# A change to a kernel

A Trainium2 kernel in Tile for eight cores. Each change is traced through the code before it is run; then its result is given, and at the end why.

## The inputs

From the reference program:

~~~python
kernel_name = 'mk_adj_resnorm_d4_adj_256_89f9fb'
~~~

The reference program's inputs, by name, type and shape, before any split over the cores:

~~~text
x: bfloat16 [16, 1024, 256]
adj: bfloat16 [16, 1024, 1024]
L0_gnn_W_q: bfloat16 [256, 256]
L0_gnn_W_k: bfloat16 [256, 256]
L0_gnn_W_v: bfloat16 [256, 256]
L0_gnn_W_e: bfloat16 [8, 1]
L0_gnn_W_o: bfloat16 [256, 256]
L1_gnn_gamma: bfloat16 [256]
L1_gnn_beta: bfloat16 [256]
L1_gnn_W_self: bfloat16 [256, 256]
L1_gnn_W_neigh: bfloat16 [256, 256]
L2_gnn_W_rel: bfloat16 [256, 256]
L2_gnn_b_rel: bfloat16 [256]
L2_gnn_W_root: bfloat16 [256, 256]
L2_gnn_ln_gamma: bfloat16 [256]
L2_gnn_ln_beta: bfloat16 [256]
L3_gnn_eps: bfloat16 [1]
L3_gnn_W1: bfloat16 [256, 512]
L3_gnn_b1: bfloat16 [512]
L3_gnn_W2: bfloat16 [512, 256]
L3_gnn_b2: bfloat16 [256]
~~~

## The kernel

This version passes the check below.

~~~python
from collections import deque
from contextlib import ExitStack
import concourse.bass as bass
from concourse import mybir
from concourse.masks import make_identity
BF = mybir.dt.bfloat16
F32 = mybir.dt.float32
I32 = mybir.dt.int32
ACT = mybir.ActivationFunctionType
ALU = mybir.AluOpType
PSUM = bass.MemoryType.PSUM
BIG = 1e30
EPS = 1e-5
NB, T, D, H, HD = 2, 8, 256, 8, 32
IB = 256
DVE_HEADS = ((3,), (1, 3))
def input_shard_spec():
    ax = ("core_a", "core_b", "hbm")
    return {"x": (ax, None, None), "adj": (ax, None, None)}
def kernel(tc, ins, outs):
    with ExitStack() as es:
        _body(tc, tc.nc, ins, outs, es)
def _body(tc, nc, ins, outs, es):
    nc.scalar.preload_act_table_set("natural_log_exp_and_others")
    const = es.enter_context(tc.tile_pool(name="const", bufs=1))
    sb = es.enter_context(tc.tile_pool(name="sb", bufs=2))
    small = es.enter_context(tc.tile_pool(name="small", bufs=4))
    ps_ = es.enter_context(tc.tile_pool(name="ps", bufs=1, space=PSUM))
    def bank(shape, dt, tag="mm"):
        return ps_.tile(shape, dt, name=tag, tag=tag, bufs={"sc": 5, "mm": 2, "acc": 1}[tag])
    xnat = [const.tile([128, T, D], BF, name=f"x0_{b}") for b in range(NB)]
    nat = {}
    def load_x(b):
        nc.sync.dma_start(out=xnat[b][:], in_=ins["x"][b].rearrange("(p t) f -> p t f", t=T))
    def load_adj(b, c):
        nat[b, c] = sb.tile([128, 2, 1024], BF, name="nat", tag="nat", bufs=3)
        nc.sync.dma_start(out=nat[b, c][:], in_=ins["adj"][b].rearrange("(p t) j -> p t j", t=T)[:, 2 * c : 2 * c + 2, :])
    def load_w(name, kt, cols, eng):
        w = const.tile([128, kt, cols], BF, name="w_" + name)
        eng.dma_start(out=w[:], in_=ins[name].rearrange("(k p) o -> p k o", p=128))
        return w
    load_x(0)
    wk, wq, wv = (load_w("L0_gnn_W_" + c, 2, D, nc.scalar) for c in "kqv")
    load_adj(0, 0)
    we_b = const.tile([128, H], BF, name="we_b")
    nc.gpsimd.dma_start(out=we_b[:], in_=ins["L0_gnn_W_e"].rearrange("h o -> (o h)").partition_broadcast(128))
    ident = const.tile([128, 128], BF, name="ident")
    make_identity(nc, ident[:])
    load_adj(0, 1)
    wo = load_w("L0_gnn_W_o", 2, D, nc.sync)
    load_adj(0, 2)
    load_adj(0, 3)
    ones = const.tile([128, 1], BF, name="ones")
    nc.vector.memset(ones[:], 1.0)
    eps_t = const.tile([128, 1], F32, name="eps_t")
    nc.vector.memset(eps_t[:], EPS)
    vx = [const.tile([128, T, H, HD + 1], BF, name=f"vx{b}") for b in range(NB)]
    for b in range(NB):
        nc.gpsimd.memset(vx[b][:, :, :, HD : HD + 1], 1.0)
    wef = const.tile([128, H], F32, name="wef")
    neg = const.tile([128, H], F32, name="neg")
    sgn = const.tile([128, H], F32, name="sgn")
    negi = const.tile([1, H], I32, name="negi")
    diag = const.tile([128, H, 128], BF, name="diag")
    nc.vector.tensor_copy(out=wef[:], in_=we_b[:])
    nc.vector.tensor_scalar(out=neg[:], in0=wef[:], scalar1=0.0, scalar2=None, op0=ALU.is_lt)
    nc.vector.tensor_copy(out=negi[:], in_=neg[0:1, :])
    nc.vector.tensor_scalar(out=sgn[:], in0=neg[:], scalar1=-2.0, scalar2=1.0, op0=ALU.mult, op1=ALU.add)
    nc.vector.tensor_tensor(out=wef[:], in0=wef[:], in1=sgn[:], op=ALU.mult)
    nc.vector.tensor_scalar(out=wef[:], in0=wef[:], scalar1=1e-20, scalar2=None, op0=ALU.max)
    nc.vector.tensor_tensor(out=wef[:], in0=wef[:], in1=sgn[:], op=ALU.mult)
    wT = {}
    def w_transpose(nm, w, eng):
        ps = bank([128, 2, D], BF, "sc")
        for kt in range(2):
            for ot in range(2):
                nc.tensor.transpose(ps[:, kt, ot * 128 : (ot + 1) * 128], w[:, ot, kt * 128 : (kt + 1) * 128], ident[:])
        wT[nm] = const.tile([128, 2, D], BF, name=f"wT{nm}")
        eng(out=wT[nm][:], in_=ps[:])
    adjT = [const.tile([128, T, 1024], BF, name=f"adjT{b}") for b in range(NB)]
    qT = [const.tile([128, 2, 1024], BF, name=f"qT{b}") for b in range(NB)]
    kT = [const.tile([128, 2, 1024], BF, name=f"kT{b}") for b in range(NB)]
    s_in = [const.tile([128, T], F32, name=f"s_in{b}") for b in range(NB)]
    s_out = [const.tile([128, T], F32, name=f"s_out{b}") for b in range(NB)]
    apn = {}
    xT = [None] * NB
    def cp(e, out, in_):
        (nc.scalar.copy if e == "A" else nc.vector.tensor_copy)(out=out, in_=in_)
    def x_transpose(b, tag, e):
        xT[b] = sb.tile([128, 2, 1024], BF, name="xT", tag="xT", bufs=1)
        for f in range(2):
            ps = bank([128, 1024], BF, tag)
            for t in range(T):
                nc.tensor.transpose(ps[:, t * 128 : (t + 1) * 128], xnat[b][:, t, f * 128 : (f + 1) * 128], ident[:])
            cp(e[f], xT[b][:, f, :], ps[:])
    def proj(b, nm, hg, ih, tag, e):
        dst = (qT if nm == "q" else kT)[b]
        ps = bank([128, 512], F32, tag)
        sl = slice(ih * 512, (ih + 1) * 512)
        for k in range(2):
            nc.tensor.matmul(ps[:], wT[nm][:, k, hg * 128 : (hg + 1) * 128], xT[b][:, k, sl], start=(k == 0), stop=(k == 1))
        if nm == "k":
            cp(e, dst[:, hg, sl], ps[:])
        elif e == "A":
            nc.scalar.mul(out=dst[:, hg, sl], in_=ps[:], mul=HD**-0.5)
        else:
            nc.vector.tensor_scalar(out=dst[:, hg, sl], in0=ps[:], scalar1=HD**-0.5, scalar2=None, op0=ALU.mult)
    def vproj(b, j2, tag, e):
        ps = bank([128, 2, D], F32, tag)
        for u in range(2):
            for k in range(2):
                jt = j2 * 2 + u
                nc.tensor.matmul(ps[:, u, :], xT[b][:, k, jt * 128 : (jt + 1) * 128], wT["v"][:, k, :], start=(k == 0), stop=(k == 1))
        for u in range(2):
            cp(e, vx[b][:, j2 * 2 + u, :, 0:HD], ps[:, u, :].rearrange("p (h d) -> p h d", d=HD))
    def adj_tile(b, c, u, tag, e, pool_an):
        if u == 0:
            apn[b, c] = sb.tile([128, 2, T, IB], BF, name="apn", tag="apn", bufs=2)
        ps = bank([128, T, 128], BF, tag)
        for tj in range(T):
            nc.tensor.transpose(ps[:, tj, :], nat[b, c][:, u, bass.DynSlice(tj, 128, T)], ident[:])
        t = 2 * c + u
        cs = slice(t * 128, (t + 1) * 128)
        us = slice(u * 128, (u + 1) * 128)
        cp(e, adjT[b][:, :, cs], ps[:])
        m = sb.tile([128, T, 128], BF, name="msk", tag="msk", bufs=2)
        nc.vector.tensor_scalar(out=m[:], in0=adjT[b][:, :, cs], scalar1=0.0, scalar2=-BIG, op0=ALU.is_equal, op1=ALU.mult)
        nc.vector.tensor_tensor(out=apn[b, c][:, 0, :, us], in0=adjT[b][:, :, cs], in1=m[:], op=ALU.add)
        (nc.gpsimd if pool_an else nc.vector).tensor_tensor(out=apn[b, c][:, 1, :, us], in0=adjT[b][:, :, cs], in1=m[:], op=ALU.subtract)
    def degrees(b, c):
        ps = bank([128, T + 2], F32, "mm")
        n = 0
        for tj in range(T):
            for u in range(2):
                nc.tensor.matmul(ps[:, tj : tj + 1], nat[b, c][:, u, bass.DynSlice(tj, 128, T)], ones[:], start=(n == 0), stop=False, skip_group_check=True)
                n += 1
        for u in range(2):
            for jt in range(T):
                nc.tensor.matmul(ps[:, T + u : T + u + 1], adjT[b][:, jt, (2 * c + u) * 128 : (2 * c + u + 1) * 128], ones[:], start=False, stop=(n == 31), skip_group_check=True)
                n += 1
        if c == 0:
            nc.vector.tensor_copy(out=s_out[b][:], in_=ps[:, 0:T])
        else:
            nc.vector.tensor_tensor(out=s_out[b][:], in0=ps[:, 0:T], in1=s_out[b][:], op=ALU.add)
        inv_sqrt(s_in[b][:, 2 * c : 2 * c + 2], ps[:, T : T + 2], 1.0, 2)
    def inv_sqrt(dst, src, sg, n):
        z = small.tile([128, n], F32, name="z", tag=f"z{n}")
        nc.vector.tensor_scalar(out=z[:], in0=src, scalar1=0.0, scalar2=None, op0=ALU.is_equal)
        nc.vector.tensor_tensor(out=dst, in0=src, in1=z[:], op=ALU.add)
        nc.scalar.activation(out=dst, in_=dst, func=ACT.Ln)
        nc.scalar.activation(out=dst, in_=dst, func=ACT.Exp, scale=-0.5)
        nc.vector.tensor_scalar(out=z[:], in0=z[:], scalar1=-sg, scalar2=sg, op0=ALU.mult, op1=ALU.add)
        nc.vector.tensor_tensor(out=dst, in0=dst, in1=z[:], op=ALU.mult)
    att = {}
    rs = [const.tile([128, 4, 2, 2, 4], F32, name=f"rs{b}") for b in range(NB)]
    def attention(b):
        pend = []
        def av(ib, hg, jp, ps, acc):
            for r in range(4):
                for u in range(2):
                    for it in range(2):
                        first = jp == 0 and u == 0 and r == 0 and it == 0
                        last = jp == 3 and u == 1 and r == 3 and it == 1
                        nc.tensor.matmul(acc[:, it, r, :], ps[r][:, u, it * 128 : (it + 1) * 128], vx[b][:, jp * 2 + u, hg * 4 + r, :],
                                         start=first, stop=last, skip_group_check=True)
            if jp == 3:
                w = rs[b][:, ib, hg, :, :]
                nc.vector.reciprocal(out=w, in_=acc[:, :, :, HD])
                nc.vector.tensor_tensor(out=att[b, ib][:, :, hg * 128 : (hg + 1) * 128].rearrange("p t (h d) -> p t h d", d=HD),
                                        in0=acc[:, :, :, 0:HD], in1=w.unsqueeze(3).to_broadcast([128, 2, 4, HD]), op=ALU.mult)
        for ib in range(4):
            isl = slice(ib * IB, (ib + 1) * IB)
            att[b, ib] = sb.tile([128, 2, D], BF, name="att", tag="att", bufs=3)
            for hg in range(2):
                acc = None
                for jp in range(4):
                    j0 = jp * 2
                    sc = [bank([128, 2, IB], F32, "sc") for _ in range(4)]
                    for u in range(2):
                        for r in range(4):
                            nc.tensor.matmul(sc[r][:, u, :], kT[b][32 * r : 32 * r + 32, hg, (j0 + u) * 128 : (j0 + u + 1) * 128],
                                             qT[b][32 * r : 32 * r + 32, hg, isl], start=(u == 0), stop=False, tile_position=(32 * r, 0), skip_group_check=True)
                    ps = []
                    for r in range(4):
                        h = hg * 4 + r
                        if r in DVE_HEADS[b]:
                            nc.vector.scalar_tensor_tensor(out=sc[r][:], in0=apn[b, ib][:, bass.ds(sel_dve[h], 1), j0 : j0 + 2, :].rearrange("p o j i -> p (o j) i"),
                                                           scalar=wef[:, h : h + 1], in1=sc[r][:], op0=ALU.mult, op1=ALU.add)
                        else:
                            nc.tensor.matmul(sc[r][:], diag[:, h, :], apn[b, ib][:, bass.ds(sel_pe[h], 1), j0 : j0 + 2, :].rearrange("p o j i -> p (o j) i"),
                                             start=False, stop=True, skip_group_check=True)
                    for r in range(4):
                        p = sb.tile([128, 2, IB], BF, name="P", tag="P", bufs=6)
                        nc.scalar.activation(out=p[:], in_=sc[r][:], func=ACT.Exp)
                        ps.append(p)
                    if pend:
                        av(*pend.pop())
                    if jp == 0:
                        acc = bank([128, 2, 4, HD + 1], F32, "acc")
                    pend.append((ib, hg, jp, ps, acc))
                    yield
            if ib == 3:
                av(*pend.pop())
                yield
    def ln(y, xo, xh=None, act=True):
        st = small.tile([128, 2, 6], F32, name="st", tag="st")
        mv = small.tile([128, 2, 2], F32, name="mv", tag="mv")
        rstd = small.tile([128, 2], F32, name="rstd", tag="rstd")
        nmr = small.tile([128, 2], F32, name="nmr", tag="nmr")
        for u in range(2):
            nc.vector.bn_stats(out=st[:, u, :], in_=y[:, u, :])
            nc.vector.bn_aggr(out=mv[:, u, :], in_=st[:, u, :])
        nc.scalar.activation(out=rstd[:], in_=mv[:, :, 1], func=ACT.Ln, bias=eps_t[:])
        nc.scalar.activation(out=rstd[:], in_=rstd[:], func=ACT.Exp, scale=-0.5)
        nc.vector.scalar_tensor_tensor(out=nmr[:], in0=mv[:, :, 0], scalar=-1.0, in1=rstd[:], op0=ALU.mult, op1=ALU.mult)
        for u in range(2):
            if act:
                nc.scalar.activation(out=xo[:, u, :], in_=y[:, u, :], func=ACT.Identity, scale=rstd[:, u : u + 1], bias=nmr[:, u : u + 1])
            else:
                nc.vector.tensor_scalar(out=xo[:, u, :], in0=y[:, u, :], scalar1=rstd[:, u : u + 1], scalar2=nmr[:, u : u + 1], op0=ALU.mult, op1=ALU.add)
        if xh is not None:
            r2 = small.tile([128, 2], F32, name="r2", tag="r2")
            nc.vector.tensor_tensor(out=r2[:], in0=rstd[:], in1=rstd[:], op=ALU.mult)
            nc.vector.tensor_tensor(out=r2[:], in0=r2[:], in1=mv[:, :, 1], op=ALU.mult)
            nc.scalar.activation(out=r2[:], in_=r2[:], func=ACT.Ln, bias=eps_t[:])
            nc.scalar.activation(out=r2[:], in_=r2[:], func=ACT.Exp, scale=-0.5)
            for u in range(2):
                nc.vector.tensor_scalar(out=xh[:, u, :], in0=xo[:, u, :], scalar1=r2[:, u : u + 1], scalar2=None, op0=ALU.mult)
    class Lazy(dict):
        def __init__(self, tag, shape, bufs):
            self.tag, self.shape, self.bufs = tag, shape, bufs
        def __missing__(self, b):
            self[b] = sb.tile(self.shape, BF, name=self.tag, tag=self.tag, bufs=self.bufs)
            return self[b]
    x1 = x2 = x3 = xo4 = Lazy("xs", [128, T, D], 2)
    hT = [Lazy("hT", [128, 2, 1024], 2)] * 2
    us = [Lazy("us", [128, T, D], 3) for _ in range(2)]
    W = {}
    def tsl(c):
        return slice(2 * c, 2 * c + 2)
    def to_T(b, l, c, src, g, be):
        ps = bank([128, 2, 256], BF)
        for f in range(2):
            for u in range(2):
                nc.tensor.transpose(ps[:, f, u * 128 : (u + 1) * 128], src[:, u, f * 128 : (f + 1) * 128], ident[:])
        for f in range(2):
            nc.vector.tensor_scalar(out=hT[l][b][:, f, c * 256 : (c + 1) * 256], in0=ps[:, f, :], scalar1=g[:, f : f + 1], scalar2=be[:, f : f + 1], op0=ALU.mult, op1=ALU.add)
    def post(b, c):
        ps = bank([128, 2, 256], BF)
        for f in range(2):
            for u in range(2):
                nc.tensor.transpose(ps[:, f, u * 128 : (u + 1) * 128], att[b, c][:, u, f * 128 : (f + 1) * 128], ident[:])
        aT = sb.tile([128, 2, 256], BF, name="aT", tag="aT")
        nc.vector.tensor_copy(out=aT[:], in_=ps[:])
        yield
        ps = bank([128, 2, D], F32)
        for u in range(2):
            for k in range(2):
                nc.tensor.matmul(ps[:, u, :], aT[:, k, u * 128 : (u + 1) * 128], wT["o"][:, k, :], start=(k == 0), stop=(k == 1))
        y = sb.tile([128, 2, D], F32, name="y", tag="y", bufs=2)
        nc.vector.tensor_tensor(out=y[:], in0=ps[:], in1=xnat[b][:, tsl(c), :], op=ALU.add)
        xh = sb.tile([128, 2, D], BF, name="xh", tag="xh", bufs=3)
        ln(y, x1[b][:, tsl(c), :], xh)
        yield
        to_T(b, 0, c, xh, W["g1"], W["be1"])
        yield
        ps = bank([128, 2, D], F32)
        for u in range(2):
            for k in range(2):
                t = 2 * c + u
                nc.tensor.matmul(ps[:, u, :], hT[0][b][:, k, t * 128 : (t + 1) * 128], W["wn"][:, k, :], start=(k == 0), stop=(k == 1))
        for u in range(2):
            t = 2 * c + u
            nc.vector.tensor_scalar(out=us[0][b][:, t, :], in0=ps[:, u, :], scalar1=s_in[b][:, t : t + 1], scalar2=None, op0=ALU.mult)
        yield
    def layer1(b):
        inv_sqrt(s_out[b][:], s_out[b][:], -1.0, T)
        for c in range(4):
            w = sb.tile([128, 2, D], F32, name="w", tag="w", bufs=2)
            ps = bank([128, 2, D], F32)
            for u in range(2):
                t = 2 * c + u
                for k in range(2):
                    nc.tensor.matmul(ps[:, u, :], hT[0][b][:, k, t * 128 : (t + 1) * 128], W["wsum"][:, k, :], start=(k == 0), stop=(k == 1))
            nc.scalar.copy(out=w[:], in_=ps[:])
            yield
            ps = bank([128, 2, D], F32)
            for u in range(2):
                t = 2 * c + u
                for jt in range(T):
                    nc.tensor.matmul(ps[:, u, :], adjT[b][:, jt, t * 128 : (t + 1) * 128], us[0][b][:, jt, :], start=(jt == 0), stop=(jt == T - 1))
                yield
            for u in range(2):
                t = 2 * c + u
                nc.vector.scalar_tensor_tensor(out=w[:, u, :], in0=ps[:, u, :], scalar=s_out[b][:, t : t + 1], in1=w[:, u, :], op0=ALU.mult, op1=ALU.add)
            a = sb.tile([128, 2, D], F32, name="a", tag="a", bufs=2)
            nc.scalar.activation(out=a[:], in_=w[:], func=ACT.Abs)
            nc.scalar.activation(out=a[:], in_=a[:], func=ACT.Exp, scale=-1.0)
            nc.scalar.activation(out=a[:], in_=a[:], func=ACT.Ln, bias=1.0)
            nc.vector.scalar_tensor_tensor(out=w[:], in0=w[:], scalar=0.0, in1=x1[b][:, tsl(c), :], op0=ALU.max, op1=ALU.add)
            y = sb.tile([128, 2, D], F32, name="y", tag="y", bufs=2)
            nc.vector.tensor_tensor(out=y[:], in0=w[:], in1=a[:], op=ALU.add)
            xh = sb.tile([128, 2, D], BF, name="xh", tag="xh", bufs=3)
            ln(y, x2[b][:, tsl(c), :], xh)
            yield
            to_T(b, 1, c, xh, W["g2"], W["be2"])
            yield
            ps = bank([128, 2, D], F32)
            for u in range(2):
                t = 2 * c + u
                for k in range(2):
                    nc.tensor.matmul(ps[:, u, :], hT[1][b][:, k, t * 128 : (t + 1) * 128], W["wrel"][:, k, :], start=(k == 0), stop=(k == 1))
            nc.scalar.copy(out=us[1][b][:, tsl(c), :], in_=ps[:])
            yield
    def layer2(b):
        for c in range(4):
            xx = sb.tile([128, 2, D], BF, name="xx", tag="xx", bufs=2)
            nc.gpsimd.tensor_tensor(out=xx[:], in0=x2[b][:, tsl(c), :], in1=x2[b][:, tsl(c), :], op=ALU.add)
            ps = bank([128, 2, D], F32)
            for u in range(2):
                t = 2 * c + u
                nc.tensor.matmul(ps[:, u, :], one_row[:], W["brel"][:], start=True, stop=False)
                for k in range(2):
                    nc.tensor.matmul(ps[:, u, :], hT[1][b][:, k, t * 128 : (t + 1) * 128], W["wroot"][:, k, :], start=False, stop=False)
                for jt in range(T):
                    nc.tensor.matmul(ps[:, u, :], adjT[b][:, jt, t * 128 : (t + 1) * 128], us[1][b][:, jt, :], start=False, stop=(jt == T - 1))
                yield
            y = sb.tile([128, 2, D], F32, name="y", tag="y", bufs=2)
            nc.vector.scalar_tensor_tensor(out=y[:], in0=ps[:], scalar=0.0, in1=xx[:], op0=ALU.max, op1=ALU.add)
            ln(y, x3[b][:, tsl(c), :])
            yield
    def layer3(b):
        h3 = sb.tile([128, 2, 1024], BF, name="h3", tag="xT", bufs=1)
        hid = {}
        def agg(ih, f):
            ps = bank([128, 512], F32)
            for jt in range(T):
                nc.tensor.matmul(ps[:], x3[b][:, jt, f * 128 : (f + 1) * 128], adjT[b][:, jt, ih * 512 : (ih + 1) * 512], start=(jt == 0), stop=False)
            for u in range(4):
                nc.tensor.matmul(ps[:, u * 128 : (u + 1) * 128], x3[b][:, ih * 4 + u, f * 128 : (f + 1) * 128], W["eident"][:], start=False, stop=(u == 3))
            cp("AD"[f], h3[:, f, ih * 512 : (ih + 1) * 512], ps[:])
        def hidden(ih, m):
            if m == 0:
                hid[ih] = sb.tile([128, 4, 512], BF, name="hid", tag="hid", bufs=1)
            isl = slice(ih * 512, (ih + 1) * 512)
            ps = bank([128, 512], F32)
            for k in range(2):
                nc.tensor.matmul(ps[:], W["w1"][:, k, m * 128 : (m + 1) * 128], h3[:, k, isl], start=(k == 0), stop=(k == 1))
            if m % 2 == 0:
                nc.scalar.activation(out=hid[ih][:, m, :], in_=ps[:], func=ACT.Relu, bias=W["b1"][:, m : m + 1])
            else:
                nc.vector.tensor_scalar(out=hid[ih][:, m, :], in0=ps[:], scalar1=W["b1"][:, m : m + 1], scalar2=0.0, op0=ALU.add, op1=ALU.max)
        def final(c):
            xb = sb.tile([128, 2, D], F32, name="xb", tag="xb", bufs=2)
            nc.gpsimd.tensor_tensor(out=xb[:], in0=x3[b][:, tsl(c), :], in1=W["b2"][:].unsqueeze(1).to_broadcast([128, 2, D]), op=ALU.add)
            ps = bank([128, 2, D], F32)
            for u in range(2):
                t = 2 * c + u
                for m in range(4):
                    nc.tensor.matmul(ps[:, u, :], hid[c // 2][:, m, (t % 4) * 128 : (t % 4 + 1) * 128], W["w2"][:, m, :], start=(m == 0), stop=(m == 3))
            y = sb.tile([128, 2, D], F32, name="y", tag="y", bufs=2)
            nc.vector.tensor_tensor(out=y[:], in0=ps[:], in1=xb[:], op=ALU.add)
            ln(y, xo4[b][:, tsl(c), :])
        for args in ((0, 0), (0, 1), (1, 0)):
            agg(*args)
            yield
        for m in range(4):
            hidden(0, m)
            yield
        agg(1, 1)
        yield
        for c in range(2):
            final(c)
            yield
        gather(b, 0)
        for m in range(4):
            hidden(1, m)
            yield
        for c in range(2, 4):
            final(c)
            yield
        gather(b, 1)
        yield
    dst = outs[0].rearrange("(r b) (p t) f -> b p r (t f)", b=NB, t=T)
    def gather(b, hf):
        ev = sb.tile([128, 8, 4 * D], BF, name="ev", tag="ev", bufs=1)
        with tc.collective(replica_groups=[list(range(8))], shared_outs=[ev[:]], sems=1) as cc:
            (recv,) = cc.sems
            n = cc.remote_dma_broadcast_einops(ev[:], xo4[b][:, hf * 4 : hf * 4 + 4, :].rearrange("p t f -> p (t f)"), remote_sem=recv, repeat="R p f -> S p R f")
            cc.wait_inc(recv, n, acquire=[ev[:]])
        for q in range(2):
            nc.sync.dma_start(out=dst[b][:, 4 * q : 4 * q + 4, hf * 4 * D : (hf + 1) * 4 * D], in_=ev[:, 4 * q : 4 * q + 4, :])
    x_transpose(0, "sc", "AD")
    w_transpose("k", wk, nc.scalar.copy)
    w_transpose("q", wq, nc.vector.tensor_copy)
    for hg in range(2):
        proj(0, "q", hg, 0, "sc", "D")
        for ih in range(2):
            proj(0, "k", hg, ih, "sc", "A")
    w_transpose("v", wv, nc.scalar.copy)
    for j2 in range(4):
        vproj(0, j2, "sc", "A")
    for u in range(2):
        adj_tile(0, 0, u, "sc", "A", False)
    for h in range(H):
        nc.vector.tensor_scalar(out=diag[:, h, :], in0=ident[:], scalar1=wef[:, h : h + 1], scalar2=None, op0=ALU.mult)
    sel_pe = [nc.tensor.value_load(negi[0:1, h : h + 1], min_val=0, max_val=1) for h in range(H)]
    dve_h = set(DVE_HEADS[0]) | set(DVE_HEADS[1])
    sel_dve = {h: nc.vector.value_load(negi[0:1, h : h + 1], min_val=0, max_val=1) for h in range(H) if h % 4 in dve_h}
    for hg in range(2):
        proj(0, "q", hg, 1, "sc", "D")
    w_transpose("o", wo, nc.vector.tensor_copy)
    one_row = const.tile([128, 128], BF, name="one_row")
    def load_rest():
        load_x(1)
        W["wn"], W["ws"] = load_w("L1_gnn_W_neigh", 2, D, nc.gpsimd), load_w("L1_gnn_W_self", 2, D, nc.gpsimd)
        def load_vec(name, kt):
            v = const.tile([128, kt], BF, name="v_" + name)
            nc.gpsimd.dma_start(out=v[:], in_=ins[name].rearrange("(k p) -> p k", p=128))
            vf = const.tile([128, kt], F32, name="vf_" + name)
            nc.gpsimd.tensor_copy(out=vf[:], in_=v[:])
            return vf
        W["g1"], W["be1"] = load_vec("L1_gnn_gamma", 2), load_vec("L1_gnn_beta", 2)
        W["wsum"] = const.tile([128, 2, D], BF, name="wsum")
        nc.gpsimd.tensor_tensor(out=W["wsum"][:], in0=W["ws"][:], in1=W["wn"][:], op=ALU.add)
        W["wrel"], W["wroot"] = load_w("L2_gnn_W_rel", 2, D, nc.gpsimd), load_w("L2_gnn_W_root", 2, D, nc.gpsimd)
        W["w1"], W["w2"] = load_w("L3_gnn_W1", 2, 512, nc.gpsimd), load_w("L3_gnn_W2", 4, D, nc.gpsimd)
        W["g2"], W["be2"] = load_vec("L2_gnn_ln_gamma", 2), load_vec("L2_gnn_ln_beta", 2)
        W["b1"] = load_vec("L3_gnn_b1", 4)
        W["b2"] = const.tile([128, D], BF, name="b2")
        nc.gpsimd.dma_start(out=W["b2"][:], in_=ins["L3_gnn_b2"][:].partition_broadcast(128))
        W["brel"] = const.tile([128, D], BF, name="brel")
        nc.gpsimd.memset(W["brel"][:], 0.0)
        nc.gpsimd.dma_start(out=W["brel"][0:1, :], in_=ins["L2_gnn_b_rel"][:].unsqueeze(0))
        nc.gpsimd.memset(one_row[:], 0.0)
        nc.gpsimd.memset(one_row[0:1, :], 1.0)
        epsb = const.tile([128, 1], BF, name="epsb")
        nc.gpsimd.dma_start(out=epsb[:], in_=ins["L3_gnn_eps"][:].partition_broadcast(128))
        eps1 = const.tile([128, 1], F32, name="eps1")
        nc.gpsimd.tensor_scalar(out=eps1[:], in0=epsb[:], scalar1=1.0, scalar2=None, op0=ALU.add)
        W["eident"] = const.tile([128, 128], BF, name="eident")
        nc.gpsimd.tensor_scalar(out=W["eident"][:], in0=ident[:], scalar1=eps1[:], scalar2=None, op0=ALU.mult)
    def call(fn, *a):
        fn(*a)
        yield
    def seq(*gens):
        for g in gens:
            yield from g
    def prep_chunk(b, c):
        for u in range(2):
            yield from call(adj_tile, b, c, u, "mm", "D", True)
        yield from call(degrees, b, c)
        if b == 0:
            load_adj(1, c)
    def prep_x1():
        yield from call(x_transpose, 1, "mm", "DD")
        for nm in "kq":
            for hg in range(2):
                for ih in range(2):
                    yield from call(proj, 1, nm, hg, ih, "mm", "D")
        for j2 in range(4):
            yield from call(vproj, 1, j2, "mm", "D")
    queue = deque()
    def background(n):
        while n > 0 and queue:
            try:
                next(queue[0])
                n -= 1
            except StopIteration:
                queue.popleft()
    def run(att_gen, steps, per):
        acc = 0.0
        for _ in range(steps):
            next(att_gen, None)
            acc += per
            background(int(acc))
            acc -= int(acc)
    load_rest()
    a0, a1 = attention(0), attention(1)
    queue.extend([call(degrees, 0, 0), call(load_adj, 1, 0), prep_chunk(0, 1)])
    run(a0, 8, 0.8)
    background(100)
    queue.extend([prep_chunk(0, 2), post(0, 0), prep_x1()])
    run(a0, 8, 1.25)
    queue.extendleft([post(0, 1), prep_chunk(0, 3)])
    queue.append(prep_chunk(1, 0))
    run(a0, 8, 2.0)
    queue.extendleft([post(0, 2)])
    run(a0, 9, 2.0)
    background(100)
    queue.extend([prep_chunk(1, 1), post(0, 3), layer1(0)])
    run(a1, 8, 2.2)
    queue.extendleft([post(1, 0), prep_chunk(1, 2)])
    queue.extend([layer2(0), layer3(0)])
    run(a1, 8, 2.2)
    queue.extendleft([post(1, 1), prep_chunk(1, 3)])
    run(a1, 8, 2.2)
    queue.extendleft([post(1, 2)])
    run(a1, 9, 2.2)
    for _ in seq(post(1, 3), layer1(1), layer2(1), layer3(1)):
        background(1)
    background(1000)
~~~

## The check

Each version is built for the chip and then run in the instruction-level simulator with its race detector on. The run must end, and the outputs must be finite and agree with the reference within bounds. A version can fail by a data race, a semaphore race, a deadlock, NaN or inf, wrong values, a read of memory that it has not written, or a refusal by the build. The simulator fills memory that was never written with NaN and refuses most reads of bytes that still belong to an earlier tile. Tile gives a tile its slot at its first write; tiles of one tag take their slots in the order in which the code first writes them, while other ready work may be reordered; a deadlock over slots is found when the kernel is built.

## Change 1, to the kernel above

~~~diff
--- before.py
+++ after.py
@@ -13,7 +13,7 @@
 EPS = 1e-5
 NB, T, D, H, HD = 2, 8, 256, 8, 32
 IB = 256
-DVE_HEADS = ((3,), (1, 3))
+DVE_HEADS = ((3,), (2, 3))
 def input_shard_spec():
     ax = ("core_a", "core_b", "hbm")
     return {"x": (ax, None, None), "adj": (ax, None, None)}
@@ -154,54 +154,58 @@
     att = {}
     rs = [const.tile([128, 4, 2, 2, 4], F32, name=f"rs{b}") for b in range(NB)]
     def attention(b):
-        pend = []
-        def av(ib, hg, jp, ps, acc):
-            for r in range(4):
+        pend = deque()
+        def av(n):
+            while len(pend) > n:
+                ib, hg, jp, r, p, acc = pend.popleft()
                 for u in range(2):
                     for it in range(2):
                         first = jp == 0 and u == 0 and r == 0 and it == 0
                         last = jp == 3 and u == 1 and r == 3 and it == 1
-                        nc.tensor.matmul(acc[:, it, r, :], ps[r][:, u, it * 128 : (it + 1) * 128], vx[b][:, jp * 2 + u, hg * 4 + r, :],
+                        if first:
+                            acc.append(bank([128, 2, 4, HD + 1], F32, "acc"))
+                        nc.tensor.matmul(acc[0][:, it, r, :], p[:, u, it * 128 : (it + 1) * 128], vx[b][:, jp * 2 + u, hg * 4 + r, :],
                                          start=first, stop=last, skip_group_check=True)
-            if jp == 3:
-                w = rs[b][:, ib, hg, :, :]
-                nc.vector.reciprocal(out=w, in_=acc[:, :, :, HD])
-                nc.vector.tensor_tensor(out=att[b, ib][:, :, hg * 128 : (hg + 1) * 128].rearrange("p t (h d) -> p t h d", d=HD),
-                                        in0=acc[:, :, :, 0:HD], in1=w.unsqueeze(3).to_broadcast([128, 2, 4, HD]), op=ALU.mult)
+                if jp == 3 and r == 3:
+                    w = rs[b][:, ib, hg, :, :]
+                    nc.vector.reciprocal(out=w, in_=acc[0][:, :, :, HD])
+                    nc.vector.tensor_tensor(out=att[b, ib][:, :, hg * 128 : (hg + 1) * 128].rearrange("p t (h d) -> p t h d", d=HD),
+                                            in0=acc[0][:, :, :, 0:HD], in1=w.unsqueeze(3).to_broadcast([128, 2, 4, HD]), op=ALU.mult)
         for ib in range(4):
             isl = slice(ib * IB, (ib + 1) * IB)
             att[b, ib] = sb.tile([128, 2, D], BF, name="att", tag="att", bufs=3)
             for hg in range(2):
-                acc = None
+                acc = []
                 for jp in range(4):
                     j0 = jp * 2
-                    sc = [bank([128, 2, IB], F32, "sc") for _ in range(4)]
+                    lag = len(pend)
+                    sc = [None] * 4
+                    def bias(r, sel):
+                        return apn[b, ib][:, bass.ds(sel[hg * 4 + r], 1), j0 : j0 + 2, :].rearrange("p o j i -> p (o j) i")
+                    for r in range(4):
+                        sc[r] = bank([128, 2, IB], F32, "sc")
+                        if r not in DVE_HEADS[b]:
+                            nc.tensor.matmul(sc[r][:], diag[:, hg * 4 + r, :], bias(r, sel_pe), start=True, stop=False, skip_group_check=True)
+                        if r < 3:
+                            lag -= 1
+                            av(max(lag, 2))
                     for u in range(2):
                         for r in range(4):
                             nc.tensor.matmul(sc[r][:, u, :], kT[b][32 * r : 32 * r + 32, hg, (j0 + u) * 128 : (j0 + u + 1) * 128],
-                                             qT[b][32 * r : 32 * r + 32, hg, isl], start=(u == 0), stop=False, tile_position=(32 * r, 0), skip_group_check=True)
-                    ps = []
+                                             qT[b][32 * r : 32 * r + 32, hg, isl], start=(u == 0 and r in DVE_HEADS[b]), stop=(u == 1),
+                                             tile_position=(32 * r, 0), skip_group_check=True)
+                    av(2)
                     for r in range(4):
                         h = hg * 4 + r
                         if r in DVE_HEADS[b]:
-                            nc.vector.scalar_tensor_tensor(out=sc[r][:], in0=apn[b, ib][:, bass.ds(sel_dve[h], 1), j0 : j0 + 2, :].rearrange("p o j i -> p (o j) i"),
-                                                           scalar=wef[:, h : h + 1], in1=sc[r][:], op0=ALU.mult, op1=ALU.add)
-                        else:
-                            nc.tensor.matmul(sc[r][:], diag[:, h, :], apn[b, ib][:, bass.ds(sel_pe[h], 1), j0 : j0 + 2, :].rearrange("p o j i -> p (o j) i"),
-                                             start=False, stop=True, skip_group_check=True)
+                            nc.vector.scalar_tensor_tensor(out=sc[r][:], in0=bias(r, sel_dve), scalar=wef[:, h : h + 1], in1=sc[r][:], op0=ALU.mult, op1=ALU.add)
                     for r in range(4):
-                        p = sb.tile([128, 2, IB], BF, name="P", tag="P", bufs=6)
+                        p = sb.tile([128, 2, IB], BF, name="P", tag="P", bufs=8)
                         nc.scalar.activation(out=p[:], in_=sc[r][:], func=ACT.Exp)
-                        ps.append(p)
-                    if pend:
-                        av(*pend.pop())
-                    if jp == 0:
-                        acc = bank([128, 2, 4, HD + 1], F32, "acc")
-                    pend.append((ib, hg, jp, ps, acc))
+                        pend.append((ib, hg, jp, r, p, acc))
                     yield
-            if ib == 3:
-                av(*pend.pop())
-                yield
+        av(0)
+        yield
     def ln(y, xo, xh=None, act=True):
         st = small.tile([128, 2, 6], F32, name="st", tag="st")
         mv = small.tile([128, 2, 2], F32, name="mv", tag="mv")
@@ -480,23 +484,31 @@
     queue.extend([call(degrees, 0, 0), call(load_adj, 1, 0), prep_chunk(0, 1)])
     run(a0, 8, 0.8)
     background(100)
-    queue.extend([prep_chunk(0, 2), post(0, 0), prep_x1()])
-    run(a0, 8, 1.25)
-    queue.extendleft([post(0, 1), prep_chunk(0, 3)])
+    queue.extend([prep_chunk(0, 2), prep_x1()])
+    run(a0, 2, 1.25)
+    queue.appendleft(post(0, 0))
+    run(a0, 6, 1.25)
+    queue.appendleft(prep_chunk(0, 3))
+    run(a0, 2, 2.0)
+    queue.appendleft(post(0, 1))
     queue.append(prep_chunk(1, 0))
     run(a0, 8, 2.0)
-    queue.extendleft([post(0, 2)])
-    run(a0, 9, 2.0)
+    queue.appendleft(post(0, 2))
+    run(a0, 7, 2.0)
     background(100)
-    queue.extend([prep_chunk(1, 1), post(0, 3), layer1(0)])
+    queue.extend([post(0, 3), prep_chunk(1, 1), layer1(0)])
     run(a1, 8, 2.2)
-    queue.extendleft([post(1, 0), prep_chunk(1, 2)])
+    queue.appendleft(prep_chunk(1, 2))
+    run(a1, 2, 2.2)
+    queue.appendleft(post(1, 0))
     queue.extend([layer2(0), layer3(0)])
+    run(a1, 6, 2.2)
+    queue.appendleft(prep_chunk(1, 3))
+    run(a1, 2, 2.2)
+    queue.appendleft(post(1, 1))
     run(a1, 8, 2.2)
-    queue.extendleft([post(1, 1), prep_chunk(1, 3)])
-    run(a1, 8, 2.2)
-    queue.extendleft([post(1, 2)])
-    run(a1, 9, 2.2)
+    queue.appendleft(post(1, 2))
+    run(a1, 7, 2.2)
     for _ in seq(post(1, 3), layer1(1), layer2(1), layer3(1)):
         background(1)
     background(1000)
~~~

### Trace

1. Hunks in diff order.
 - `DVE_HEADS` for batch 1 goes from `(1, 3)` to `(2, 3)`. This touches `sel_dve`, `sel_pe` and which `sc` banks VectorE writes.
 - In `attention`, `pend` becomes a deque of single heads. `av(n)` drains down to n entries and allocates `acc` lazily (tag "acc", 1 bank).
 - The step body moves the bias matmul ahead of the scores with `start=True`, interleaves `av`, changes start/stop on the scores, and raises tag "P" from 6 to 8 slots. The tail becomes `av(0)`.
 - The driver gives each `post(b, c)` a later queue point and splits the `run` calls. Tags touched include att, apn, mm, nat and us.

2. Heads. `dve_h` becomes {2, 3}. `sel_dve` holds h = 2, 3, 6, 7, again four registers, and `sel_pe` holds all eight. `bias(r, sel)` indexes `sel[hg * 4 + r]`. Batch 0 asks VectorE for h = 3, 7 and batch 1 asks for 2, 3, 6, 7, all present. The closure reads `ib`, `hg` and `j0` during the same trip, so no late binding bites. The stt takes `apn` from SBUF and `sc` from PSUM, so it has only one PSUM tensor input.

3. Accumulation in `sc`. Is the has_written state right when the bias comes first? For a PE head, `start=True` on `sc[r][:]` covers all 512 columns and 128 partitions, so every bit is set. Score u=0 adds to columns 0-255 and u=1 adds to 256-511, both with start False. For a DVE head, `start=(u == 0 and r in DVE_HEADS[b])` clears the bank and writes the first half; u=1 meets clear bits and overwrites. The Trainium skill's PSUM page states both behaviours: add where the bit is set, overwrite where it is clear. VectorE then adds the bias in place. The sum is the same as before.

4. Row tiles. Scores r=0..3 use row tiles 32r and write four different `sc` tiles, hence four banks. The u=0 and u=1 writes of one bank share a row tile. The bias matmul is a full 128-row matmul, so its rows contain row group r. The hazard on the PSUM page is between different row tiles of one tiling mode. Here the two instructions share rows of the array, and matmuls start and complete in program order. That leaves only a small doubt about how a checker models the full-row/K=32 pair.

5. Trip counts of the drain.
 - Step 0: `pend` is empty and nothing pops. Four entries are added.
 - Step 1: lag=4. r=0 calls `av(3)`, popping r0; r=1 calls `av(2)`, popping r1; later calls pop nothing. 2 + 4 = 6.
 - Step 2: lag=6. `av(5)`, `av(4)`, `av(3)`, then `av(2)` pop four: r2, r3 of step 0 and r0, r1 of step 1.
 - Every later step k does the same. After step 31, `av(0)` in the 33rd `next` empties it.

6. P slots. Step k's four exps reuse the slots of step k-2's four tiles. The last two of those are popped in step k by the `av(2)` before the exps. So 8 slots suffice and every release is emitted earlier. With 6 entries live there is no cycle.

7. `sc` slots. There are five, and first writes follow allocation order: for b=0, biases 0, 1, 2 then score 3; for b=1, biases 0, 1 then scores 2, 3. Bias r=0 takes the fifth slot. The others wait for exps of the previous step, already emitted, which need P slots freed by earlier `av` calls. The `av` between biases needs only work emitted earlier, so no cycle forms.

8. `acc`. The list `acc = []` is shared by the 16 entries of one (ib, hg). Entry jp=0, r=0 appends the bank at `first`. Entry jp=3, r=3 reads it with `reciprocal` and the multiply. Pops are FIFO, so the old reads are emitted before the new first write. Only the first matmul carries start, and r, u, it keep the old order. One bank holds 2*4*33*4 = 1056 bytes. This closes.

9. Does any `post` get emitted before its `att` is complete? Chunk ib ends at step 8ib+7, and its r2, r3 pop in step 8ib+9, that is the (8ib+10)th `next`.
 - Batch 0: post(0,0) is queued after 8+2 = 10, post(0,1) after 18, post(0,2) after 26, post(0,3) after 33.
 - Batch 1: 10, 18, 26, and 33 for post(1,3).
 All are exact, with no slack but no shortfall.

10. Does any bias read an `apn` not yet emitted, or a write steal a live slot?
 - `prep_chunk(0, 2)` runs both adj tiles in steps 8 and 9, reusing apn[0,0], last read at step 7.
 - `prep_chunk(0, 3)` runs in steps 16-17, over apn[0,1], last read at step 15.
 - In steps 18-25 there are 16 items: post(0,1) 4, prep_x1 10 (3 of 13 were done), then two of `prep_chunk(1, 0)` at step 25, over apn[0,2], last read at 23.
 - `degrees(1, 0)` follows in the next run, after post(0,2).
 - prep(1,1) comes after post(0,3), within the first four steps of a1, ahead of step 8. prep(1,2) is at steps 8-9 and prep(1,3) at 16-17, each over a finished chunk.
 Each `s_in` column is also emitted before the `post` that reads it.

11. `att` has three slots. att[0,3] needs post(0,0); att[1,0] needs post(0,1); att[1,1] needs post(0,2); att[1,2] needs post(0,3); att[1,3] needs post(1,0). All are emitted before those first writes.

12. "mm" banks held across a yield. layer1(0) stands at item 10 after the first 17 items, 11 after the next 4, and 20 after 13 more (4 for post(1,0)). Item 20 is inside chunk 3 with `ps` half written, while prep(1,3) uses "mm"; when post(1,1) uses "mm", `ps` is fully written but not yet read. The finishing matmuls and the stt are not first writes and depend on none of the inserted work, so they may be scheduled and release the bank. Later, post(1,2) arrives with layer2(0) at item 10, again holding one `ps`. layer3(0) then stands at 9 when the tail begins.

13. SBUF bytes per partition.
 - Large const tiles: 8192+4096+256+8448+2048+4096+32768+16384+512+5120+4096+1536 = 87552.
 - `sb`: nat 12288, apn 16384, xT 4096, msk 4096, P 8192, att 3072, xs 8192, hT 8192, us 12288, aT 2048, y 4096, xh 3072, w 4096, a 4096, xx 2048, hid 4096, xb 4096, ev 16384 = 120832.
 - Small tiles padded to 32 bytes: about 736 in const and 1024 in `small`.
 - Total: about 210144 against about 208 KiB, the usable figure on the skill's SBUF page. It fits with about 2.7 KB over.

14. Weighing. No certain fault was found. The residual doubts are the thin SBUF margin and step 12's held banks. The riskiest new access is post's read of `att`, which comes with zero steps of slack; it is closed by `av(2)` in step 8ib+9 together with `run(a0, 2, 1.25)` before `queue.appendleft(post(0, 0))`. The forecast is that the version passes.

Verdict before the run: it passes the check (chance of passing: 83 in 100).

### Result

The version passed the check.

## Why change 1 passed

A near version produced NaN or inf:

~~~text
concourse.bass_interp.WorkerFailure: Worker process crashed during simulation: 1 (exit code 1), 2 (exit code 1), 3 (exit code 1), 4 (exit code 1), 5 (exit code 1), 6 (exit code 1), 7 (exit code 1), 8 (exit code 1)
Worker 1 raised bass_rust.NonfiniteError: mm_1898 has 32768 nan elements, 50%
(The other workers' errors are in this exception's `raised`, and on stderr.)
~~~

From that version to this one:

~~~diff
--- before.py
+++ after.py
@@ -485,21 +485,29 @@
     run(a0, 8, 0.8)
     background(100)
-    queue.extend([prep_chunk(0, 2), post(0, 0), prep_x1()])
-    run(a0, 8, 1.25)
-    queue.extendleft([post(0, 1), prep_chunk(0, 3)])
+    queue.extend([prep_chunk(0, 2), prep_x1()])
+    run(a0, 2, 1.25)
+    queue.appendleft(post(0, 0))
+    run(a0, 6, 1.25)
+    queue.appendleft(prep_chunk(0, 3))
+    run(a0, 2, 2.0)
+    queue.appendleft(post(0, 1))
     queue.append(prep_chunk(1, 0))
     run(a0, 8, 2.0)
-    queue.extendleft([post(0, 2)])
-    run(a0, 9, 2.0)
+    queue.appendleft(post(0, 2))
+    run(a0, 7, 2.0)
     background(100)
-    queue.extend([prep_chunk(1, 1), post(0, 3), layer1(0)])
+    queue.extend([post(0, 3), prep_chunk(1, 1), layer1(0)])
     run(a1, 8, 2.2)
-    queue.extendleft([post(1, 0), prep_chunk(1, 2)])
+    queue.appendleft(prep_chunk(1, 2))
+    run(a1, 2, 2.2)
+    queue.appendleft(post(1, 0))
     queue.extend([layer2(0), layer3(0)])
+    run(a1, 6, 2.2)
+    queue.appendleft(prep_chunk(1, 3))
+    run(a1, 2, 2.2)
+    queue.appendleft(post(1, 1))
     run(a1, 8, 2.2)
-    queue.extendleft([post(1, 1), prep_chunk(1, 3)])
-    run(a1, 8, 2.2)
-    queue.extendleft([post(1, 2)])
-    run(a1, 9, 2.2)
+    queue.appendleft(post(1, 2))
+    run(a1, 7, 2.2)
     for _ in seq(post(1, 3), layer1(1), layer2(1), layer3(1)):
         background(1)
~~~

The risk is that `post` reads `att[b, c]` before its last heads are drained. With `av(2)`, heads r=2 and r=3 of a chunk's last step stay in `pend` for two more `next` calls. Chunk 2's second half is therefore written only in the 26th `next`. A tile's reader must be emitted after its writer, since dependencies follow the traced order.

The near version ran `queue.extendleft([post(0, 2)])` after 24 steps, then `run(a0, 9, 2.0)`. The 25th `next` was followed by two background items, so the transposes of `post(0, 2)` were emitted one `next` too early. Columns 128 to 255 (hg=1) of `att[0, 2]` were not yet written. Its bank `[128, 2, 256]` holds 65536 elements, and the f=1 half is 32768, exactly the "32768 nan elements, 50%" of `mm_1898`. The message names no batch. `post(0, 2)` is likely, because `att[0, 2]` takes the third, never used slot.

Here `run(a0, 2, 2.0)` and `run(a0, 8, 2.0)` put `queue.appendleft(post(0, 2))` after 26 steps. In the starting kernel `av` ran one step behind, so the 25th `next` completed the chunk.

On a chip. No chip run of this version is shown, and a pass in the simulator leaves that open.

The trace in hindsight. The forecast was right, and step 9 decided it by counting queue points against drains.

Step 9, "the (8ib+10)th `next`": for ib=3 that gives 34, while `av(0)` finishes in the 33rd, the figure the step then uses.

Steps 9 and 14, "no slack" and "zero steps of slack": `run` calls `next` before `background`, so `post(0,0)`, queued after 10, starts after the 11th; chunks 0 to 2 have one `next` to spare.

Steps 6 and 14 name the wrong call. With six entries in `pend`, `av(max(lag, 2))` runs as `av(5)` and `av(4)` after the r=0 and r=1 slots, and these pop r2 and r3 of step k-2. The closing `av(2)` pops r1 of step k-1. The pops still come before the exps, so the conclusions hold.

Step 1, "each `post(b, c)` a later queue point": only chunks 0 to 2 move later. `post(0, 3)` and `post(1, 3)` still come after 33 steps, as before.

The pass settles the build doubts of steps 12 and 13 (held "mm" banks, SBUF fit). Step 4's array doubt is settled for the simulator only.

To carry over. When a change makes a software pipeline drain later, count for each consumer queued by hand the generator step in which its last producer is emitted, and compare it with the first step in which that consumer can run.
